# A change to a kernel

A Trainium2 kernel in raw Bass. Each change is traced through the code before it is run; then its result is given, and at the end why.

## The inputs

From the reference program:

~~~python
kernel_name = 'mk_flamingo_gated_d2_seqx_r8_11a623'
~~~

The reference program's inputs, by name, type and shape:

~~~text
x: float32 [16, 128, 128]
ctx_1024: float32 [16, 128, 128]
g_xattn: float32 [2]
g_ffn: float32 [2]
L0_xattn_Wq: float32 [128, 128]
L0_xattn_bq: float32 [128]
L0_xattn_Wk: float32 [128, 128]
L0_xattn_bk: float32 [128]
L0_xattn_Wv: float32 [128, 128]
L0_xattn_bv: float32 [128]
L0_xattn_Wo: float32 [128, 128]
L0_xattn_bo: float32 [128]
L0_ffn_router_w: float32 [128, 8]
L0_ffn_router_b: float32 [8]
L0_ffn_w1: float32 [8, 128, 1024]
L0_ffn_w2: float32 [8, 512, 128]
L1_xattn_w_q: float32 [128, 128]
L1_xattn_w_k: float32 [128, 128]
L1_xattn_w_v: float32 [128, 128]
L1_xattn_w_o: float32 [128, 128]
L1_ffn_W1: float32 [8, 128, 512]
L1_ffn_b1: float32 [8, 512]
L1_ffn_W2: float32 [8, 512, 128]
L1_ffn_b2: float32 [8, 128]
~~~

## The kernel

This version passes the check below. Parts that the changes do not touch are left out, as marked.

~~~python
import numpy as np
import concourse.bass as bass
from concourse import mybir
from contextlib import ExitStack
STOP = "end"
class Chain:
    def __init__(self, eng, sem):
        self.eng, self.sem, self.base, self.k, self.inside = eng, sem, 0, 0, None
    def link(self, ins):
        ins.then_inc(self.sem, 1)
        self.k += 1
        self.eng.wait_ge(self.sem, self.base + self.k)
    def enter(self, i, per):
        self.inside = (self.base + self.k, per)
        self.base, self.k = self.base + self.k + i * per, 0
    def leave(self, turns):
        start, per = self.inside
        assert self.k == per, (self.k, per)
        self.base, self.k, self.inside = start + per * turns, 0, None
class Lin:
    def __init__(self, j, a, b):
        self.j, self.a, self.b = j, a if j is not None else 0, b
    def __add__(self, n):
        return Lin(self.j, self.a, self.b + n)
    def __sub__(self, n):
        return self + -n
    def __mul__(self, n):
        return Lin(self.j, self.a * n, self.b * n)
    def value(self):
        return self.b if self.j is None else self.j * self.a + self.b
def wait(eng, sem, count):
    if isinstance(count, Lin):
        if count.b <= 0:
            assert count.j is None
            return
        count = count.value()
    elif count <= 0:
        return
    eng.wait_ge(sem, count)
FFN = (512, 512)
def build(nc, A, out):
    f32, bf16, i32 = mybir.dt.float32, mybir.dt.bfloat16, mybir.dt.int32
    ALU, ACT, AX = mybir.AluOpType, mybir.ActivationFunctionType, mybir.AxisListType.X
    ds = bass.ds
    NB, T, D = A["x"].shape
    H, HD = 16, 8
    NE = A["rw"].shape[1]
# ... lines 48 to 50 left out
    G, GB = 4, NB // 4
    GT = GB * T
    NTOK = NB * T
    K = NTOK // T + NE - 1
    KP = K + 1
    R = 4
    EPS = 1e-5
    NEWTON = 3
    ROUND = 1.5 * 2.0 ** 23
    PARTS = 3
    SK = PARTS * PARTS * HD
    HU = H // 2
    NU = 2 * NB
    VW = 32
    WARM = (26, 22, 30, 14, 44, 12, 4)
    ctx = ExitStack()
    def sb(name, shape, dt=f32):
        return ctx.enter_context(nc.sbuf_tensor(name, shape, dt))
    def sem(name):
        return ctx.enter_context(nc.semaphore(name))
    def bc(ap, at, n):
        shape = list(ap.shape)
        return ap.unsqueeze(at).broadcast_to(shape[:at] + [n] + shape[at:])
    def scratch(name, shape, dt=f32):
        return nc.dram_tensor(name, shape, dt, kind="Internal").ap()
    with ctx:
# ... lines 77 to 82 left out
        bank = [ctx.enter_context(nc.psum_tensor(f"bank{i}", [128, 512], f32)) for i in range(4)]
        pairA = ctx.enter_context(nc.psum_tensor("pairA", [128, 2, 512], f32))
        pairB = ctx.enter_context(nc.psum_tensor("pairB", [128, 2, 512], f32))
# ... lines 86 to 90 left out
        before = sb("before", [128, 128], bf16)
# ... lines 92 to 101 left out
        tg = sb("tg", [128, 4])
# ... lines 103 to 114 left out
        ctx_s = sb("ctx_s", [128, NB, D])
        big = sb("big", [128, NB, 128])
        ctxT = sb("ctxT", [128, NTOK])
        vals = sb("vals", [128, NB, D])
        vpad = sb("vpad", [128, 2, H, VW])
        qs = sb("qs", [SK, 2, H, 2 * T], bf16)
        ks = sb("ks", [SK, 2, H, 2 * T], bf16)
        prob = sb("prob", [128, 2, HU, T])
        negm = sb("negm", [128, 2, HU])
        mparts = sb("mparts", [128, 2, PARTS, HU], bf16)
        mrow = sb("mrow", [PARTS * HU, 2, T], bf16)
        osb = sb("osb", [128, 512])
        rl = sb("rl", [128, H])
        an = sb("an", [128, D])
        anT = sb("anT", [128, T])
# ... lines 130 to 142 left out
        parts = sb("parts", [128, G, PARTS, GT], bf16)
        res = sb("res", [128, 2, GT])
# ... lines 145 to 150 left out
        r16 = sb("r16", [128, 8, NB])
# ... lines 152 to 156 left out
        maxp = sb("maxp", [128, NB])
# ... lines 158 to 168 left out
        S = {}
        def s(name):
            if name not in S:
                S[name] = sem("s_" + name)
            return S[name]
        PE, DV, AC, SP, PO = [], [], [], [], []
        ch = {}
        def chain(eng, name):
            if name not in ch:
                ch[name] = Chain(eng, s("chain_" + name))
            return ch[name]
        MEAN, RSTD, NMR = (lnv[:, k, :] for k in (6, 3, 7))
        def stats(eng, b):
            return eng.bn_stats(st[:, b, :].rearrange("p a d -> p (a d)"), x[:, b, :].rearrange("p a d -> p (a d)"))
        def rstd(tag, last):
            def dve(eng):
                c = chain(eng, "dve")
                last(eng, c)
# ... lines 187 to 205 left out
        def normalise(tag, who):
            def dve(eng, b):
                return eng.tensor_scalar(xn[:, b, :], x[:, b, :], MEAN[:, b:b + 1], RSTD[:, b:b + 1], ALU.subtract, ALU.mult)
            def act(eng, b):
                return eng.activation(xn[:, b, :], x[:, b, :], ACT.Identity, bias=NMR[:, b:b + 1], scale=RSTD[:, b:b + 1])
# ... lines 211 to 216 left out
                def run(eng, mine=mine, name=name, one=one):
                    eng.wait_ge(s("rstd"), "abcd".index(tag) + 1)
                    for g in range(G):
                        for j in mine:
                            i = one(eng, g * GB + j)
                        i.then_inc(s(f"xn{name}"), 1)
                queue.append(run)
            def ready(eng, g):
                for name in sorted(set(who)):
                    eng.wait_ge(s(f"xn{name}"), before_[name] + g + 1)
            return ready
        def warm(eng, bank_, n):
            for _ in range(n):
                eng.matmul(bank_, onesb[:, :], fill_b[:, :], start=True, stop=True)
        def load_x(eng, g):
            eng.dma_start(x[:, g * GB:(g + 1) * GB, :], A["x"][g * GB:(g + 1) * GB].rearrange("b t d -> t b d")).then_inc(s(f"x_in{g}"), 16)
# ... lines 233 to 249 left out
        def loads_act(eng):
            for g in range(G // 2, G):
                load_x(eng, g)
            eng.dma_start(gates[:, :], A["gates"].broadcast_to((128, 4))).then_inc(s("gates"), 16)
            for g in range(G):
                eng.dma_start(ctx_s[:, g * GB:(g + 1) * GB, :], A["ctx"][g * GB:(g + 1) * GB].rearrange("b t d -> t b d")).then_inc(s(f"ctx{g}"), 16)
            eng.wait_ge(s("gates"), 16)
            eng.activation(tg[:, :], gates[:, :], ACT.Tanh).then_inc(s("tg"), 1)
        AC.append(loads_act)
        def consts(eng):
            eng.memset(onesb[:, :], 1.0)
            eng.memset(fill_b[:, :], 0.0).then_inc(s("fill"), 1)
            eng.memset(ident[:, :], 0.0).then_inc(s("c0"), 1)
            eng.wait_ge(s("c0"), 1)
            eng.affine_select(out=ident[:, :], in_=ident[:, :], compare_op=ALU.not_equal, fill=1.0,
                              base=0, pattern=[[-1, 128]], channel_multiplier=1).then_inc(s("ident"), 1)
            eng.memset(onehot_b[:, :, :], 0.0).then_inc(s("c0"), 1)
            eng.memset(onesf[:, :], 1.0)
            eng.memset(len_row[:, :], float(T))
            eng.wait_ge(s("c0"), 2)
            eng.affine_select(out=onehot_b[:, :, :], in_=onehot_b[:, :, :], compare_op=ALU.not_equal, fill=1.0,
                              base=0, pattern=[[1, NB], [-1, NB]], channel_multiplier=0).then_inc(s("onehot"), 1)
            eng.memset(before[:, :], 1.0)
            eng.memset(pick[:, :, :], 0.0)
            eng.iota(iota_e[:, :], pattern=[[1, NE]], base=0, channel_multiplier=0, allow_small_or_imprecise_dtypes=True)
# ... lines 275 to 284 left out
            for i in range(PARTS):
                eng.affine_select(out=pick[:, :, :], in_=pick[:, :, :], compare_op=ALU.not_equal, fill=1.0,
                                  base=-i * HU, pattern=[[-1, HU], [0, T]], channel_multiplier=1).then_inc(s("c0"), 1)
                eng.wait_ge(s("c0"), 4 + i)
            eng.tensor_copy(identb[:, :], ident[:, :])
            eng.memset(vpad[:, :, :, :], 0.0).then_inc(s("c0"), 1)
            eng.wait_ge(s("c0"), 4 + PARTS)
            eng.memset(vpad[:, :, :, HD:HD + 1], 1.0).then_inc(s("consts"), 1)
            eng.wait_ge(s("w1"), 16 * 9)
            eng.tensor_tensor(b2a[:, :], b2a[:, :], b2b[:, :], ALU.add).then_inc(s("b2pair"), 1)
# ... lines 295 to 298 left out
        def a_stats(eng, c):
            for b in range(NB):
                if b % GB == 0:
                    eng.wait_ge(s(f"x_in{b // GB}"), 16)
                i = stats(eng, slice(b, b + 1))
            c.link(i)
        rstd("a", a_stats)
        def a_weights(eng):
            eng.wait_ge(s("onehot"), 1)
            eng.tensor_tensor(ohr[:, :, :], onehot_b[:, :, :], bc(RSTD, 2, NB), ALU.mult).then_inc(s("ohr"), 1)
        DV.append(a_weights)
        def a_csum(eng):
            for g in range(G):
                eng.wait_ge(s("ctxT"), g + 1)
                i = eng.reduce_sum(sumsT[:, 1, g * GB:(g + 1) * GB], ctxT[:, g * GT:(g + 1) * GT].rearrange("p (b t) -> p b t", t=T), AX)
            i.then_inc(s("csum"), 1)
# ... lines 315 to 387 left out
        def a_pool(eng):
            eng.wait_ge(s("wvo"), 1)
            eng.wait_ge(s("xsum"), 1)
            eng.tensor_tensor(x[:, :, :], x[:, :, :], bc(bvo[:, :], 1, NB), ALU.add).then_inc(s("xb"), 1)
        PO.append(a_pool)
        def a_sp(eng):
            eng.wait_ge(s("band"), 1)
            eng.dma_start(band_d, band[:, :]).then_inc(s("band_d"), 16)
            eng.wait_ge(s("band_d"), 16)
            src = bass.AP(band_d.tensor, 0, [[1, T], [2 * T, NB], [1, T]])
            for g in range(G):
                eng.dma_start(big[:, g * GB:(g + 1) * GB, :], src[:, g * GB:(g + 1) * GB, :]).then_inc(s(f"C{g}"), 16)
        SP.append(a_sp)
        def k_act(eng):
            for g in range(G):
                eng.wait_ge(s("kr1"), g + 1)
                eng.activation(parts[:, g, 1, :], res[:, g % 2, :], ACT.Copy).then_inc(s("k2"), 1)
        AC.append(k_act)
        def k_dve(eng):
            def rest(g):
                eng.wait_ge(s("k2"), g + 1)
                eng.tensor_tensor(parts[:, g, 2, :], res[:, g % 2, :], parts[:, g, 1, :], ALU.subtract).then_inc(s("kp"), 1)
            for g in range(G):
                if g >= 2:
                    rest(g - 2)
                    eng.wait_ge(s("kp"), g - 1)
                eng.wait_ge(s("k1"), g + 1)
                eng.tensor_tensor(res[:, g % 2, :], bank[g], parts[:, g, 0, :], ALU.subtract).then_inc(s("kr1"), 1)
            rest(G - 2)
            rest(G - 1)
        DV.append(k_dve)
        def k_sp(eng):
            for g in range(G):
                eng.wait_ge(s("kp"), g + 1)
                for i in range(PARTS):
                    eng.dma_start(kstack_d[:, i, :, g * GT:(g + 1) * GT].rearrange("j p t -> p j t"), parts[:, g, :, :])\
                       .then_inc(s("kstack_d"), 16)
        SP.append(k_sp)
        def ctxmix_pe(eng):
            def mixed(g):
                eng.wait_ge(s("gt"), g + 1)
                if g >= 2:
                    eng.wait_ge(s("x1"), g - 1)
                for j in range(GB):
                    i = eng.matmul(bank[6 + g % 2][:, j * D:(j + 1) * D], gt[:, g % 2, j * T:(j + 1) * T], wvo[:, :], start=True, stop=True)
                i.then_inc(s("mix"), 1)
# ... lines 434 to 445 left out
        def ctxmix_act(eng):
            for g in range(G):
                eng.wait_ge(s("gtp"), g + 1)
                if g >= 2:
                    eng.wait_ge(s("mix"), g - 1)
                eng.activation(gt[:, g % 2, :], bank[4 + g % 2], ACT.Copy).then_inc(s("gt"), 1)
        AC.append(ctxmix_act)
        def ctxmix_dve(eng):
            eng.wait_ge(s("xb"), 1)
            for g in range(G):
                eng.wait_ge(s("mix"), g + 1)
                v = x[:, g * GB:(g + 1) * GB, :].rearrange("p b d -> p (b d)")
                eng.tensor_tensor(v, bank[6 + g % 2], v, ALU.add).then_inc(s("x1"), 1)
                eng.wait_ge(s("x1"), g + 1)
                for j in range(GB):
                    i = stats(eng, slice(g * GB + j, g * GB + j + 1))
            chain(eng, "dve").link(i)
        DV.append(ctxmix_dve)
        def finish(eng):
            eng.wait_ge(s("final"), 1)
            eng.dma_start(out.rearrange("b t d -> t b d"), x[:, :, :]).then_inc(s("out"), 16)
            eng.wait_ge(s("out"), 16)
        def done():
            def last(eng):
                eng.wait_ge(s("out"), 16)
            DV.append(lambda eng: chain(eng, "dve").link(eng.tensor_copy(lnv[:, 0, 0:1], ident[:, 0:1])))
            DV.append(lambda eng: eng.tensor_copy(lnv[:, 1, 0:1], ident[:, 0:1]).then_inc(s("final"), 1))
            SP.append(finish)
        def emit():
            with nc.Block() as block:
                for deco, steps in ((block.tensor, PE), (block.vector, DV), (block.scalar, AC), (block.sync, SP), (block.gpsimd, PO)):
                    def body(eng, steps=steps):
                        for f in steps:
                            f(eng)
                    deco(body)
# ... lines 481 to 486 left out
        def nearest(eng, c, dst, src):
            c.link(eng.tensor_scalar(dst, src, ROUND, None, ALU.add))
            c.link(eng.tensor_scalar(dst, dst, -ROUND, None, ALU.add))
        def values():
            def v_pe(eng):
                for g in range(G):
                    eng.wait_ge(s("xbT"), G)
                    if g >= 2:
                        eng.wait_ge(s("v"), g - 1)
                    for j in range(GB):
                        i = eng.matmul(bank[g % 2][:, j * 128:(j + 1) * 128], ctxT[:, g * GT + j * T:g * GT + (j + 1) * T], wv1[:, :],
                                       start=True, stop=True)
                    i.then_inc(s("vproj"), 1)
                eng.wait_ge(s("v"), G)
            PE.append(v_pe)
            def v_act(eng):
                for g in range(G):
                    eng.wait_ge(s("vproj"), g + 1)
                    eng.activation(vals[:, g * GB:(g + 1) * GB, :],
                                   bank[g % 2].rearrange("p (b d) -> p b d", b=GB), ACT.Copy).then_inc(s("v"), 1)
# ... lines 507 to 509 left out
            def pe(eng):
                eng.wait_ge(s("oh"), nth)
                eng.matmul(bank[3][:, 0:(NB + 1) * NE], before[:, :], ohb[:, :, :].rearrange("p b e -> p (b e)"), start=True, stop=False)
                for b in range(NB):
                    i = eng.matmul(bank[3][:, (b + 1) * NE:(NB + 1) * NE].rearrange("p (b e) -> p b e", e=NE), onesb[:, :],
                                   bc(ohb[:, b, :], 1, NB - b), start=False, stop=(b == NB - 1))
                i.then_inc(s("rank"), 1)
# ... lines 517 to 559 left out
            def pe2(eng):
                eng.wait_ge(s("hot"), nth)
                for b in range(NB):
                    i = eng.matmul(bank[4][:, 0:3 * KP], ohp[:, b, :], ohk[:, b, :, :].rearrange("p a k -> p (a k)"),
                                   start=(b == 0), stop=(b == NB - 1))
                i.then_inc(s("inv"), 1)
                warm(eng, bank[5], WARM[3])
            PE.append(pe2)
            def sp(eng):
                v = rows_d[tag].rearrange("(b t) d -> t b d", t=T)
                for g in range(G):
                    xn_ready(eng, g)
                    eng.dma_start(v[:, g * GB:(g + 1) * GB, :], xn[:, g * GB:(g + 1) * GB, :]).then_inc(s("rows_" + tag), 16)
            SP.append(sp)
        class Tile:
            def __init__(self, j, k):
                self.j, self.at = j, k
                self.k, self.r, self.turn = Lin(j, R, k), k % R, Lin(j, 1, k // R)
                self.first, self.last = (j is None and k == n for n in (0, K - 1))
                self.bank = k % 2
            def plus(self, d):
                return Tile(self.j, self.at + d)
        PEEL = R + 1
        TURNS = (K - PEEL) // R
        def tiles(step):
            def run(eng):
                for k in range(PEEL):
                    step(eng, Tile(None, k))
                with eng.Fori(0, TURNS) as j:
                    for k in range(PEEL, PEEL + R):
                        step(eng, Tile(j, k))
                for k in range(PEEL + TURNS * R, K):
                    step(eng, Tile(None, k))
            return run
# ... lines 594 to 597 left out
            def logits(g):
                eng.wait_ge(s("xbT"), g + 1)
                for b in range(g * GB, (g + 1) * GB):
                    i = eng.matmul(bank[6][:, b * NE:(b + 1) * NE], big[:, b, :], rw[:, :], start=True, stop=True)
                return i
# ... lines 603 to 613 left out
        def b_act(eng):
            for g in range(G):
                eng.wait_ge(s("xbTp"), g + 1)
                eng.wait_ge(s("gtp"), G)
                eng.activation(big[:, g * GB:(g + 1) * GB, :], bank[g % 2].rearrange("p (b t) -> p b t", b=GB), ACT.Copy)\
                   .then_inc(s("xbT"), 1)
            eng.wait_ge(s("shifted"), 1)
            eng.activation(lw[:, 1, :, :], lw[:, 0, :, :], ACT.Exp).then_inc(s("lexp"), 1)
        AC.append(b_act)
        def b_dve(eng):
# ... lines 624 to 626 left out
            c.link(eng.reduce_max(r16[:, 1, :], logit[:, :, :], AX))
            eng.tensor_tensor(lw[:, 0, :, :], logit[:, :, :], bc(r16[:, 1, :], 2, NE), ALU.subtract).then_inc(s("shifted"), 1)
            eng.wait_ge(s("consts"), 1)
            c.link(eng.tensor_tensor(oh[:, :, :], logit[:, :, :], bc(r16[:, 1, :], 2, NE), ALU.is_equal))
            c.link(eng.scalar_tensor_tensor(lw[:, 2, :, :], oh[:, :, :], -float(NE), bc(iota_e[:, :], 1, NB), ALU.mult, ALU.add))
            c.link(eng.tensor_reduce(r16[:, 2, :], lw[:, 2, :, :], AX, ALU.min))
            c.link(eng.tensor_scalar(r16[:, 3, :], r16[:, 2, :], float(NE), None, ALU.add))
            c.link(eng.tensor_tensor(oh[:, :, :], bc(iota_e[:, :], 1, NB), bc(r16[:, 3, :], 2, NE), ALU.is_equal))
            eng.tensor_copy(ohb[:, 0:NB, :], oh[:, :, :]).then_inc(s("oh"), 1)
            eng.wait_ge(s("lexp"), 1)
            c.link(eng.reduce_sum(r16[:, 4, :], lw[:, 1, :, :], AX))
            c.link(eng.reciprocal(r16[:, 5, :], r16[:, 4, :]))
            eng.tensor_scalar(maxp[:, :], r16[:, 5, :], tg[:, 2:3], None, ALU.mult)
        DV.append(b_dve)
        route("b", ready_b, values)
        def experts(tag, wts, steps):
            gated = steps == 1
            nth = "bd".index(tag) + 1
            CH = C0 if gated else C1
            UP = 2 * F0 if gated else F1
            WD = W0 if gated else W1
# ... lines 648 to 650 left out
            def ring(t, j):
                if gated:
                    return t.k, t.r, t.turn
                return t.k * 2 + j, (2 * t.r + j) % R, Lin(t.j, 2, (2 * t.at + j) // R)
            def weights(eng, t):
                for j in range(steps):
                    q, slot, use = ring(t, j)
                    e = eng.value_load(te_i[0:1, j, ds(t.k.value(), 1)], min_val=0, max_val=NE - 1)
                    wait(eng, n["yp"], q - R + 1)
                    eng.dma_start(wring[:, slot, 0:WD], wts[ds(e, 1)].rearrange("a p w -> (a p) w")).then_inc(w_in[slot], 16)
                    if not gated and j == 0:
                        wait(eng, n["y"], t.k - R + 1)
                        eng.dma_start(b2r[:, t.r, :], b2pair_d[ds(e, 1), :].broadcast_to((128, D))).then_inc(b2_in[t.r], 16)
            def sp(eng):
                eng.wait_ge(s("te"), nth)
                if not gated:
                    eng.wait_ge(s("b2pair_d"), 16)
                tiles(weights)(eng)
            SP.append(sp)
            def turn_over(eng, t):
                wait(eng, n["xT"], t.k)
                wait(eng, xt_in[t.r], (t.turn + 1) * 16)
                eng.transpose(bank[0][:, 0:T], xt[:, t.r, :], ident[:, :]).then_inc(n["xTp"], 1)
            def up(eng, t, j):
# ... lines 675 to 682 left out
                P = (pairA, pairB)[hb]
# ... lines 684 to 715 left out
            def act_step(eng, t):
                for j in range(steps):
                    q, slot, use = ring(t, j)
                    hb = t.bank if gated else j
                    P = (pairA, pairB)[hb]
# ... lines 721 to 735 left out
            def y_copy(eng, t):
                wait(eng, n["yp"], (t.k + 1) * steps)
                wait(eng, y_out[t.r], t.turn * 16)
                eng.activation(ysb[:, t.r, :], bank[1 + t.bank][:, 0:D], ACT.Copy).then_inc(n["y"], 1)
            AC.append(tiles(act_step))
            def y_add(eng, t):
                wait(eng, n["yp"], (t.k + 1) * steps)
                wait(eng, b2_in[t.r], (t.turn + 1) * 16)
                wait(eng, y_out[t.r], t.turn * 16)
                eng.tensor_tensor(ysb[:, t.r, :], bank[1 + t.bank][:, 0:D], b2r[:, t.r, :], ALU.add).then_inc(n["y"], 1)
            def xT(eng, t):
                wait(eng, n["xTp"], t.k + 1)
                wait(eng, n["h"], (t.k - 1) * steps)
                eng.tensor_copy(xtT[:, t.bank, :], bank[0][:, 0:T]).then_inc(n["xT"], 1)
            def dve_step(eng, t):
                if t.first:
                    xT(eng, t)
                for j in range(steps):
                    q, slot, use = ring(t, j)
                    hb = t.bank if gated else j
                    P = (pairA, pairB)[hb]
# ... lines 757 to 780 left out
            AHEAD = R - 1
            def gather(eng, t):
                wait(eng, n["xTp"], t.k - R + 1)
                eng.indirect_dma_start(out=xt[:, t.r, :], out_offset=None, in_=rows_d[tag],
                                       in_offset=bass.IndirectOffsetOnAxis(ap=inv_i[:, 0, t.at:t.at + 1], axis=0)).then_inc(xt_in[t.r], 16)
            def scatter(eng, t):
                wait(eng, n["y"], t.k + 1)
                eng.indirect_dma_start(out=back_d[tag], out_offset=bass.IndirectOffsetOnAxis(ap=inv_i[:, 1, t.at:t.at + 1], axis=0),
                                       in_=ysb[:, t.r, :], in_offset=None).then_inc(y_out[t.r], 16)
            def pool(eng):
                eng.wait_ge(s("gather"), nth)
                eng.wait_ge(s("rows_" + tag), 16 * G)
                every = [Tile(None, k) for k in range(K)]
                for t in every[:AHEAD]:
                    gather(eng, t)
                eng.wait_ge(s("scatter"), nth)
                for t in every:
                    if t.at + AHEAD < K:
                        gather(eng, every[t.at + AHEAD])
                    scatter(eng, t)
            PO.append(pool)
            def sp_back(eng):
                for r in range(R):
                    eng.wait_ge(y_out[r], 16 * ((K - r + R - 1) // R))
                v = back_d[tag][0:NTOK, :].rearrange("(b t) d -> t b d", t=T)
                for g in range(G):
                    eng.dma_start(ctx_s[:, g * GB:(g + 1) * GB, :], v[:, g * GB:(g + 1) * GB, :]).then_inc(s(f"back{g}"), 16)
            SP.append(sp_back)
        experts("b", A["wts0"], 1)
        def b_add(eng):
            for b in range(NB):
                if b % GB == 0:
                    eng.wait_ge(s(f"back{b // GB}"), 16)
                i = eng.scalar_tensor_tensor(x[:, b, :], ctx_s[:, b, :], maxp[:, b:b + 1], x[:, b, :], ALU.mult, ALU.add)
                if b % GB == GB - 1:
                    i.then_inc(s("x2"), 1)
                    eng.wait_ge(s("x2"), b // GB + 1)
                    for j in range(b - GB + 1, b + 1):
                        i = stats(eng, slice(j, j + 1))
            chain(eng, "dve").link(i)
        DV.append(b_add)
        if STOP == "B":
            DV.append(lambda eng: eng.wait_ge(s("x2"), G))
            SP.append(lambda eng: [eng.wait_ge(s("kstack_d"), 16 * G * PARTS)])
            done()
            emit()
            return
        rstd("c", lambda eng, c: None)
        ready_c = normalise("c", "DDAP")
        def q_pe(eng):
            eng.wait_ge(s("back0"), 16)
            warm(eng, bank[7], WARM[4])
            def product(g):
                eng.wait_ge(s("xcT"), g + 1)
                if g >= 2:
                    eng.wait_ge(s("qr1"), g - 1)
                eng.matmul(bank[2 + g % 2], wq1[:, :], big[:, g * GB:(g + 1) * GB, :].rearrange("p b t -> p (b t)"), start=True, stop=True)\
                   .then_inc(s("qproj"), 1)
            for g in range(G):
                ready_c(eng, g)
                if g >= 2:
                    eng.wait_ge(s("xcT"), g - 1)
                for j in range(GB):
                    i = eng.transpose(bank[g % 2][:, j * T:(j + 1) * T], xn[:, g * GB + j, :], ident[:, :])
                i.then_inc(s("xcTp"), 1)
                if g >= 1:
                    product(g - 1)
            product(G - 1)
            warm(eng, bank[7], WARM[5])
        PE.append(q_pe)
        QS = HD ** -0.5
        def q_act(eng):
            for g in range(G):
                eng.wait_ge(s("xcTp"), g + 1)
                eng.activation(big[:, g * GB:(g + 1) * GB, :].rearrange("p b t -> p (b t)"), bank[g % 2], ACT.Copy).then_inc(s("xcT"), 1)
                eng.wait_ge(s("qproj"), g + 1)
                eng.activation(parts[:, g, 0, :], bank[2 + g % 2], ACT.Copy, scale=QS).then_inc(s("q1"), 1)
                eng.wait_ge(s("qr1"), g + 1)
                eng.activation(parts[:, g, 1, :], res[:, g % 2, :], ACT.Copy).then_inc(s("q2"), 1)
        AC.append(q_act)
        def q_dve(eng):
            for g in range(G):
                eng.wait_ge(s("q1"), g + 1)
                if g >= 2:
                    eng.wait_ge(s("qp"), g - 1)
                eng.scalar_tensor_tensor(res[:, g % 2, :], bank[2 + g % 2], QS, parts[:, g, 0, :], ALU.mult, ALU.subtract).then_inc(s("qr1"), 1)
                eng.wait_ge(s("q2"), g + 1)
                eng.tensor_tensor(parts[:, g, 2, :], res[:, g % 2, :], parts[:, g, 1, :], ALU.subtract).then_inc(s("qp"), 1)
        DV.append(q_dve)
        BODY = 2 * GB
        LAG = 7
        class At:
            def __init__(self, j, turn, r):
                self.j, self.turn, self.r = j, Lin(j, 1, turn), r
                self.lo = BODY * turn + r
            def on(self, k):
                return self.j is not None or 0 <= self.lo - k < NU
            def unit(self, k):
                return Lin(self.j, BODY, self.lo - k)
            def batch(self, k):
                return Lin(self.j, BODY // 2, (self.lo - k) // 2)
            def half(self, k):
                return (self.r - k) % 2
            def pair(self, k):
                return ((self.r - k) // 2) % 2
        def units(step):
            def run(eng):
                for r in range(BODY):
                    step(eng, At(None, 0, r))
                with eng.Fori(0, NU // BODY - 1) as j:
                    for r in range(BODY):
                        step(eng, At(j, 1, r))
                for r in range(LAG):
                    step(eng, At(None, NU // BODY, r))
            return run
        def c_sp(eng):
            def write(g):
                eng.wait_ge(s("qp"), g + 1)
                for j in range(PARTS):
                    eng.dma_start(qstack_d[j, :, :, g * GT:(g + 1) * GT].rearrange("i p t -> p i t"), parts[:, g, :, :])\
                       .then_inc(s(f"qstack{g}"), 16)
            def load(pair, t_, d_):
                v = d_.rearrange("j i (d h) t -> (j i d) h t", h=H)
                eng.dma_start(t_[:, pair % 2, :, :], v[:, :, pair * 2 * T:(pair + 1) * 2 * T]).then_inc(s(f"qk{pair % 2}"), 16)
            eng.wait_ge(s("kstack_d"), 16 * PARTS * G)
            for pair in range(2):
                load(pair, ks, kstack_d)
            for g in range(G):
                write(g)
                if g == 0:
                    eng.wait_ge(s("qstack0"), 16 * PARTS)
                    for pair in range(2):
                        load(pair, qs, qstack_d)
            for pair in range(2, NB // 2):
                if pair % 2 == 0:
                    eng.wait_ge(s(f"qstack{pair // 2}"), 16 * PARTS)
                wait(eng, s("ST"), (pair - 1) * 4)
                load(pair, ks, kstack_d)
                load(pair, qs, qstack_d)
        SP.append(c_sp)
        def c_pe(eng):
            def heads(r):
                slot, off, u = (r // 4) % 2, ((r // 2) % 2) * T, r % 2
                return [(h, qs[:, slot, u * HU + h, off:off + T], ks[:, slot, u * HU + h, off:off + T]) for h in range(HU)]
            def step(eng, at):
                if at.on(1):
                    wait(eng, s("mparts"), at.unit(0))
                    wait(eng, s("mrow"), at.unit(1))
                    eng.transpose(mTp, mparts[:, at.half(1), :, :].rearrange("p i h -> p (i h)"), identb[:, :]).then_inc(s("mT"), 1)
                if at.on(0):
                    if at.r % 4 == 0:
                        wait(eng, s(f"qk{at.r // 4}"), (at.turn + 1) * 32)
                    wait(eng, s("mx"), at.unit(0))
                    for h, q_, k_ in heads(at.r):
                        i = eng.matmul(pairA[:, h // 4, (h % 4) * T:(h % 4 + 1) * T], q_, k_, start=True, stop=True)
                    i.then_inc(s("S"), 1)
                    if at.j is None and at.lo < 4:
                        warm(eng, bank[2], WARM[6])
                if at.on(1):
                    wait(eng, s("mrow"), at.unit(0))
                    wait(eng, s("P"), at.unit(1))
                    for h, q_, k_ in heads((at.r - 1) % BODY):
                        o = pairB[:, h // 4, (h % 4) * T:(h % 4 + 1) * T]
                        eng.matmul(o, k_, q_, start=True, stop=False)
                        i = eng.matmul(o, pick[:, h, :], mrow[:, at.half(1), :], start=False, stop=True)
                    i.then_inc(s("ST"), 1)
                if at.on(2):
                    u = at.half(2)
                    wait(eng, s("P"), at.unit(1))
                    if u == 0:
                        wait(eng, s("osb"), at.batch(2))
                        wait(eng, s("vp"), at.batch(0))
                    for h in range(HU):
                        hh = u * HU + h
                        i = eng.matmul(bank[1][32 * (hh % 4):32 * (hh % 4) + 32, (hh // 4) * T:(hh // 4 + 1) * T],
                                       vpad[:, at.pair(2), hh, :], prob[:, at.half(2), h, :], start=True, stop=True,
                                       tile_position=(0, 32 * (hh % 4)))
                    i.then_inc(s("O"), 1)
                if at.r % 2 == 0 and at.on(4):
                    wait(eng, s("osb"), at.batch(2))
                    wait(eng, s("an"), at.batch(4))
                    for j in range(4):
                        i = eng.transpose(bank[2][:, j * 128:(j + 1) * 128], osb[:, j * 128:(j + 1) * 128], ident[:, :])
                    i.then_inc(s("oT"), 1)
                if at.r % 2 == 1 and at.on(5):
                    wait(eng, s("an"), at.batch(3))
                    wait(eng, s("x3"), at.batch(5))
                    eng.transpose(bank[3][:, 0:T], an[:, :], ident[:, :]).then_inc(s("anTp"), 1)
                if at.r % 2 == 0 and at.on(6):
                    wait(eng, s("anT"), at.batch(4))
                    eng.matmul(bank[3][:, T:T + D], anT[:, :], wo1[:, :], start=True, stop=True).then_inc(s("proj"), 1)
            units(step)(eng)
        PE.append(c_pe)
        def c_act(eng):
            def step(eng, at):
                if at.on(1):
                    wait(eng, s("mT"), at.unit(0))
                    wait(eng, s("ST"), at.unit(2))
                    eng.activation(mrow[:, at.half(1), :], mTp, ACT.Copy).then_inc(s("mrow"), 1)
                if at.r % 2 == 0 and at.on(4):
                    wait(eng, s("O"), at.unit(2))
                    wait(eng, s("oT"), at.batch(4))
                    eng.activation(osb[:, :], bank[1], ACT.Copy).then_inc(s("osb"), 1)
                if at.on(1):
                    wait(eng, s("ST"), at.unit(0))
                    wait(eng, s("O"), at.unit(2))
                    eng.activation(prob[:, at.half(1), :, :].rearrange("p h t -> p (h t)"), pairB[:, :, :].rearrange("p a t -> p (a t)"), ACT.Exp)\
                       .then_inc(s("P"), 1)
                if at.r % 2 == 1 and at.on(5):
                    wait(eng, s("anTp"), at.batch(3))
                    wait(eng, s("proj"), at.batch(5))
                    eng.activation(anT[:, :], bank[3][:, 0:T], ACT.Copy).then_inc(s("anT"), 1)
            units(step)(eng)
        AC.append(c_act)
        def c_dve(eng):
            c = chain(eng, "dve")
            def step(eng, at):
                if at.on(0):
                    wait(eng, s("S"), at.unit(0) + 1)
                    m = negm[:, 0, :]
                    mp = mparts[:, at.half(0), :, :]
                    wait(eng, s("mT"), at.unit(1))
                    i = eng.reduce_max(m, pairA[:, :, :].rearrange("p a (h t) -> p (a h) t", t=T), AX)
                    i.then_inc(s("mx"), 1)
                    wait(eng, s("mx"), at.unit(0) + 1)
                    c.link(eng.tensor_scalar(mp[:, 0, :], m, -1.0, None, ALU.mult))
                    c.link(eng.scalar_tensor_tensor(negm[:, 1, :], m, -1.0, mp[:, 0, :], ALU.mult, ALU.subtract))
                    c.link(eng.tensor_copy(mp[:, 1, :], negm[:, 1, :]))
                    eng.tensor_tensor(mp[:, 2, :], negm[:, 1, :], mp[:, 1, :], ALU.subtract).then_inc(s("mparts"), 1)
                if at.r % 2 == 0 and at.on(4):
                    wait(eng, s("oT"), at.batch(2))
                    wait(eng, s("anTp"), at.batch(4))
                    v = bank[2].rearrange("p (h c) -> p h c", c=VW)
                    i = eng.reciprocal(rl[:, :], v[:, :, HD])
                    i.then_inc(s("rl"), 1)
                    wait(eng, s("rl"), at.batch(2))
                    eng.tensor_tensor(an[:, :].rearrange("p (h c) -> p h c", c=HD), v[:, :, 0:HD], bc(rl[:, :], 2, HD), ALU.mult)\
                       .then_inc(s("an"), 1)
                if at.r % 2 == 0 and at.on(6):
                    wait(eng, s("proj"), at.batch(4))
                    xb = x[:, ds(at.batch(6).value(), 1), :].rearrange("p a d -> p (a d)")
                    eng.tensor_tensor(xb, bank[3][:, T:T + D], xb, ALU.add).then_inc(s("x3"), 1)
                if at.r % 2 == 1 and at.on(7):
                    wait(eng, s("x3"), at.batch(7) + 1)
                    stats(eng, ds(at.batch(7).value(), 1)).then_inc(s("st_d"), 1)
            for r in range(BODY):
                step(eng, At(None, 0, r))
            with eng.Fori(0, G - 1) as j:
                c.enter(j, 3 * BODY)
                for r in range(BODY):
                    step(eng, At(j, 1, r))
            c.leave(G - 1)
            for r in range(LAG + 1):
                step(eng, At(None, NU // BODY, r))
        DV.append(c_dve)
        def c_pool(eng):
            eng.wait_ge(s("v"), G)
            def fill(turn, slot):
                b = turn * 2 + slot
                wait(eng, s("O"), (b - 1) * 2)
                eng.tensor_copy(vpad[:, slot, :, 0:HD], vals[:, ds(b.value(), 1), :].rearrange("p a (h d) -> p (a h) d", h=H))\
                   .then_inc(s("vp"), 1)
            fill(Lin(None, 0, 0), 0)
            fill(Lin(None, 0, 0), 1)
            with eng.Fori(0, NB // 2 - 1) as j:
                fill(Lin(j, 1, 1), 0)
                fill(Lin(j, 1, 1), 1)
        PO.append(c_pool)
        if STOP == "C":
            DV.append(lambda eng: eng.wait_ge(s("x3"), NB))
            done()
            emit()
            return
        rstd("d", lambda eng, c: eng.wait_ge(s("st_d"), NB))
        ready_d = normalise("d", "AAAP")
        def d_dve(eng):
# ... lines 1057 to 1071 left out
            nearest(eng, c, c_, a_)
            c.link(eng.tensor_tensor(d_, c_, a_, ALU.is_gt))
            c.link(eng.tensor_tensor(c_, c_, d_, ALU.subtract))
            c.link(eng.scalar_tensor_tensor(e_, c_, -float(NE), b_, ALU.mult, ALU.add))
            c.link(eng.tensor_tensor(oh[:, :, :], bc(iota_e[:, :], 1, NB), bc(e_, 2, NE), ALU.is_equal))
            eng.tensor_copy(ohb[:, 0:NB, :], oh[:, :, :]).then_inc(s("oh"), 1)
            eng.tensor_scalar(maxp[:, 0:1], tg[:, 3:4], 0.5, None, ALU.mult).then_inc(s("half_gate"), 1)
        DV.append(d_dve)
        route("d", ready_d)
        experts("d", A["wts1"], 2)
        def d_add(eng):
            eng.wait_ge(s("half_gate"), 1)
            for b in range(NB):
                if b % GB == 0:
                    eng.wait_ge(s(f"back{b // GB}"), 32)
                i = eng.scalar_tensor_tensor(x[:, b, :], ctx_s[:, b, :], maxp[:, 0:1], x[:, b, :], ALU.mult, ALU.add)
                if b % GB == GB - 1:
                    i.then_inc(s("x4"), 1)
        DV.append(d_add)
        def d_out(eng):
            o = out.rearrange("b t d -> t b d")
            for g in range(G):
                eng.wait_ge(s("x4"), g + 1)
                eng.dma_start(o[:, g * GB:(g + 1) * GB, :], x[:, g * GB:(g + 1) * GB, :]).then_inc(s("out"), 16)
            eng.wait_ge(s("out"), 16 * G)
        SP.append(d_out)
        emit()
_OUT = (16, 128, 128)
def kernel(x, ctx_1024, g_xattn, g_ffn, L0_xattn_Wq, L0_xattn_bq, L0_xattn_Wk, L0_xattn_bk, L0_xattn_Wv, L0_xattn_bv,
# ... lines 1101 to 1104 left out
    def rev(w):
        return w.reshape(*w.shape[:-1], 16, 8)[..., ::-1].reshape(w.shape)
    def dh(w):
        return w.reshape(128, 16, 8).transpose(0, 2, 1).reshape(128, 128)
    def rows(w):
        return w.reshape(8, -1, 128, 128).transpose(0, 2, 1, 3).reshape(8, 128, -1)
# ... lines 1111 to 1125 left out
    aps = {k: nc.dram_tensor("in_" + k, v.shape, mybir.dt.from_np(v.dtype), kind="ExternalInput").ap() for k, v in arrays.items()}
    out = nc.dram_tensor("out_x", _OUT, mybir.dt.float32, kind="ExternalOutput").ap()
# ... lines 1128 to 1131 left out
~~~

## The check

Each version is built for the chip and then run in the instruction-level simulator with its race detector on. The run must end, and the outputs must be finite and agree with the reference within bounds. A version can fail by a data race, a semaphore race, a deadlock, NaN or inf, wrong values, a read of memory that it has not written, or a refusal by the build. The simulator fills memory that was never written with NaN and refuses most reads of bytes that still belong to an earlier tile. The race detector takes semaphore waits and drains, with what follows from them, as order. Queue order serves between TensorE's matmuls and transposes, except in the row-tile case below; on another engine it does not order a compute instruction's write after an earlier compute instruction's read, whatever the distance. It also counts as data races, when nothing orders them, two engines on one PSUM bank and 32-partition quadrant, reads included; two matmuls from different row tiles of one tiling mode into one bank and quadrant; and two Pool instructions in which different Q7 cores both read or both write the same 16 partitions, the cores being counted from each operand's start partition. A wait on an engine's compute instruction covers its earlier compute instructions. Most reads of SBUF or PSUM bytes last written under another tensor's name are refused, padding included.

## Change 1, to the kernel above

~~~diff
--- before.py
+++ after.py
@@ -62,7 +62,7 @@
     HU = H // 2
     NU = 2 * NB
     VW = 32
-    WARM = (26, 22, 30, 14, 44, 12, 4)
+    WARM = (26, 22, 30, 14, 44, 0, 4)
     ctx = ExitStack()
     def sb(name, shape, dt=f32):
         return ctx.enter_context(nc.sbuf_tensor(name, shape, dt))
@@ -120,7 +120,8 @@
         qs = sb("qs", [SK, 2, H, 2 * T], bf16)
         ks = sb("ks", [SK, 2, H, 2 * T], bf16)
         prob = sb("prob", [128, 2, HU, T])
-        negm = sb("negm", [128, 2, HU])
+        maxi = sb("maxi", [128, 2, HU])
+        mrest = sb("mrest", [128, 2, HU])
         mparts = sb("mparts", [128, 2, PARTS, HU], bf16)
         mrow = sb("mrow", [PARTS * HU, 2, T], bf16)
         osb = sb("osb", [128, 512])
@@ -177,6 +178,7 @@
             if name not in ch:
                 ch[name] = Chain(eng, s("chain_" + name))
             return ch[name]
+        BY_DVE, BY_POOL = (0, 1), (2, 3)
         MEAN, RSTD, NMR = (lnv[:, k, :] for k in (6, 3, 7))
         def stats(eng, b):
             return eng.bn_stats(st[:, b, :].rearrange("p a d -> p (a d)"), x[:, b, :].rearrange("p a d -> p (a d)"))
@@ -636,7 +638,7 @@
             eng.wait_ge(s("lexp"), 1)
             c.link(eng.reduce_sum(r16[:, 4, :], lw[:, 1, :, :], AX))
             c.link(eng.reciprocal(r16[:, 5, :], r16[:, 4, :]))
-            eng.tensor_scalar(maxp[:, :], r16[:, 5, :], tg[:, 2:3], None, ALU.mult)
+            eng.tensor_scalar(maxp[:, :], r16[:, 5, :], tg[:, 2:3], None, ALU.mult).then_inc(s("maxp"), 1)
         DV.append(b_dve)
         route("b", ready_b, values)
         def experts(tag, wts, steps):
@@ -807,18 +809,33 @@
                     eng.dma_start(ctx_s[:, g * GB:(g + 1) * GB, :], v[:, g * GB:(g + 1) * GB, :]).then_inc(s(f"back{g}"), 16)
             SP.append(sp_back)
         experts("b", A["wts0"], 1)
-        def b_add(eng):
-            for b in range(NB):
-                if b % GB == 0:
-                    eng.wait_ge(s(f"back{b // GB}"), 16)
-                i = eng.scalar_tensor_tensor(x[:, b, :], ctx_s[:, b, :], maxp[:, b:b + 1], x[:, b, :], ALU.mult, ALU.add)
-                if b % GB == GB - 1:
-                    i.then_inc(s("x2"), 1)
-                    eng.wait_ge(s("x2"), b // GB + 1)
-                    for j in range(b - GB + 1, b + 1):
-                        i = stats(eng, slice(j, j + 1))
+        def gated_add(eng, sem_, gate):
+            c = chain(eng, "pool")
+            for g in range(G):
+                eng.wait_ge(s(f"back{g}"), 16 if gate.shape[1] == NB else 32)
+                mine = slice(g * GB + BY_POOL[0], g * GB + BY_POOL[-1] + 1)
+                got = ctx_s[:, mine, :]
+                if gate.shape[1] == NB:
+                    c.link(eng.tensor_tensor(got, got, bc(gate[:, mine], 2, D), ALU.mult))
+                else:
+                    c.link(eng.tensor_scalar(got, got, gate, None, ALU.mult))
+                eng.tensor_tensor(x[:, mine, :], x[:, mine, :], got, ALU.add).then_inc(sem_, 1)
+        def b_pool(eng):
+            eng.wait_ge(s("maxp"), 1)
+            gated_add(eng, s("x2P"), maxp[:, :])
+        PO.append(b_pool)
+        def b_dve2(eng):
+            for g in range(G):
+                eng.wait_ge(s(f"back{g}"), 16)
+                for b in (g * GB + j for j in BY_DVE):
+                    i = eng.scalar_tensor_tensor(x[:, b, :], ctx_s[:, b, :], maxp[:, b:b + 1], x[:, b, :], ALU.mult, ALU.add)
+                i.then_inc(s("x2D"), 1)
+                eng.wait_ge(s("x2D"), g + 1)
+                eng.wait_ge(s("x2P"), g + 1)
+                for j in range(GB):
+                    i = stats(eng, slice(g * GB + j, g * GB + j + 1))
             chain(eng, "dve").link(i)
-        DV.append(b_add)
+        DV.append(b_dve2)
         if STOP == "B":
             DV.append(lambda eng: eng.wait_ge(s("x2"), G))
             SP.append(lambda eng: [eng.wait_ge(s("kstack_d"), 16 * G * PARTS)])
@@ -850,22 +867,29 @@
         PE.append(q_pe)
         QS = HD ** -0.5
         def q_act(eng):
-            for g in range(G):
-                eng.wait_ge(s("xcTp"), g + 1)
-                eng.activation(big[:, g * GB:(g + 1) * GB, :].rearrange("p b t -> p (b t)"), bank[g % 2], ACT.Copy).then_inc(s("xcT"), 1)
-                eng.wait_ge(s("qproj"), g + 1)
-                eng.activation(parts[:, g, 0, :], bank[2 + g % 2], ACT.Copy, scale=QS).then_inc(s("q1"), 1)
-                eng.wait_ge(s("qr1"), g + 1)
-                eng.activation(parts[:, g, 1, :], res[:, g % 2, :], ACT.Copy).then_inc(s("q2"), 1)
+            for g in range(G + 2):
+                if g < G:
+                    eng.wait_ge(s("xcTp"), g + 1)
+                    eng.activation(big[:, g * GB:(g + 1) * GB, :].rearrange("p b t -> p (b t)"), bank[g % 2], ACT.Copy).then_inc(s("xcT"), 1)
+                if 1 <= g < G + 1:
+                    eng.wait_ge(s("qproj"), g)
+                    eng.activation(parts[:, g - 1, 0, :], bank[2 + (g - 1) % 2], ACT.Copy, scale=QS).then_inc(s("q1"), 1)
+                if 1 <= g - 1:
+                    eng.wait_ge(s("qr1"), g - 1)
+                    eng.activation(parts[:, g - 2, 1, :], res[:, g % 2, :], ACT.Copy).then_inc(s("q2"), 1)
         AC.append(q_act)
         def q_dve(eng):
-            for g in range(G):
-                eng.wait_ge(s("q1"), g + 1)
-                if g >= 2:
-                    eng.wait_ge(s("qp"), g - 1)
-                eng.scalar_tensor_tensor(res[:, g % 2, :], bank[2 + g % 2], QS, parts[:, g, 0, :], ALU.mult, ALU.subtract).then_inc(s("qr1"), 1)
+            def rest(g):
                 eng.wait_ge(s("q2"), g + 1)
                 eng.tensor_tensor(parts[:, g, 2, :], res[:, g % 2, :], parts[:, g, 1, :], ALU.subtract).then_inc(s("qp"), 1)
+            for g in range(G):
+                if g >= 2:
+                    rest(g - 2)
+                    eng.wait_ge(s("qp"), g - 1)
+                eng.wait_ge(s("q1"), g + 1)
+                eng.scalar_tensor_tensor(res[:, g % 2, :], bank[2 + g % 2], QS, parts[:, g, 0, :], ALU.mult, ALU.subtract).then_inc(s("qr1"), 1)
+            rest(G - 2)
+            rest(G - 1)
         DV.append(q_dve)
         BODY = 2 * GB
         LAG = 7
@@ -890,7 +914,7 @@
                 with eng.Fori(0, NU // BODY - 1) as j:
                     for r in range(BODY):
                         step(eng, At(j, 1, r))
-                for r in range(LAG):
+                for r in range(LAG + 1):
                     step(eng, At(None, NU // BODY, r))
             return run
         def c_sp(eng):
@@ -993,20 +1017,11 @@
             units(step)(eng)
         AC.append(c_act)
         def c_dve(eng):
-            c = chain(eng, "dve")
             def step(eng, at):
                 if at.on(0):
                     wait(eng, s("S"), at.unit(0) + 1)
-                    m = negm[:, 0, :]
-                    mp = mparts[:, at.half(0), :, :]
-                    wait(eng, s("mT"), at.unit(1))
-                    i = eng.reduce_max(m, pairA[:, :, :].rearrange("p a (h t) -> p (a h) t", t=T), AX)
-                    i.then_inc(s("mx"), 1)
-                    wait(eng, s("mx"), at.unit(0) + 1)
-                    c.link(eng.tensor_scalar(mp[:, 0, :], m, -1.0, None, ALU.mult))
-                    c.link(eng.scalar_tensor_tensor(negm[:, 1, :], m, -1.0, mp[:, 0, :], ALU.mult, ALU.subtract))
-                    c.link(eng.tensor_copy(mp[:, 1, :], negm[:, 1, :]))
-                    eng.tensor_tensor(mp[:, 2, :], negm[:, 1, :], mp[:, 1, :], ALU.subtract).then_inc(s("mparts"), 1)
+                    wait(eng, s("mparts"), at.unit(1))
+                    eng.reduce_max(maxi[:, at.half(0), :], pairA[:, :, :].rearrange("p a (h t) -> p (a h) t", t=T), AX).then_inc(s("mx"), 1)
                 if at.r % 2 == 0 and at.on(4):
                     wait(eng, s("oT"), at.batch(2))
                     wait(eng, s("anTp"), at.batch(4))
@@ -1023,6 +1038,26 @@
                 if at.r % 2 == 1 and at.on(7):
                     wait(eng, s("x3"), at.batch(7) + 1)
                     stats(eng, ds(at.batch(7).value(), 1)).then_inc(s("st_d"), 1)
+            units(step)(eng)
+        DV.append(c_dve)
+        def c_pool(eng):
+            c = chain(eng, "pool")
+            eng.wait_ge(s("v"), G)
+            def step(eng, at):
+                if at.on(0):
+                    wait(eng, s("mx"), at.unit(0) + 1)
+                    wait(eng, s("mT"), at.unit(1))
+                    m, rest, mp = maxi[:, at.half(0), :], mrest[:, at.half(0), :], mparts[:, at.half(0), :, :]
+                    eng.tensor_scalar(mp[:, 0, :], m, -1.0, None, ALU.mult)
+                    c.link(eng.tensor_scalar(rest, m, -1.0, None, ALU.mult))
+                    c.link(eng.tensor_tensor(rest, rest, mp[:, 0, :], ALU.subtract))
+                    c.link(eng.tensor_copy(mp[:, 1, :], rest))
+                    eng.tensor_tensor(mp[:, 2, :], rest, mp[:, 1, :], ALU.subtract).then_inc(s("mparts"), 1)
+                if at.r % 2 == 1 and at.on(1):
+                    b = at.batch(1)
+                    wait(eng, s("O"), (b - 1) * 2)
+                    eng.tensor_copy(vpad[:, at.pair(1), :, 0:HD], vals[:, ds(b.value(), 1), :].rearrange("p a (h d) -> p (a h) d", h=H))\
+                       .then_inc(s("vp"), 1)
             for r in range(BODY):
                 step(eng, At(None, 0, r))
             with eng.Fori(0, G - 1) as j:
@@ -1030,21 +1065,7 @@
                 for r in range(BODY):
                     step(eng, At(j, 1, r))
             c.leave(G - 1)
-            for r in range(LAG + 1):
-                step(eng, At(None, NU // BODY, r))
-        DV.append(c_dve)
-        def c_pool(eng):
-            eng.wait_ge(s("v"), G)
-            def fill(turn, slot):
-                b = turn * 2 + slot
-                wait(eng, s("O"), (b - 1) * 2)
-                eng.tensor_copy(vpad[:, slot, :, 0:HD], vals[:, ds(b.value(), 1), :].rearrange("p a (h d) -> p (a h) d", h=H))\
-                   .then_inc(s("vp"), 1)
-            fill(Lin(None, 0, 0), 0)
-            fill(Lin(None, 0, 0), 1)
-            with eng.Fori(0, NB // 2 - 1) as j:
-                fill(Lin(j, 1, 1), 0)
-                fill(Lin(j, 1, 1), 1)
+            step(eng, At(None, NU // BODY, 0))
         PO.append(c_pool)
         if STOP == "C":
             DV.append(lambda eng: eng.wait_ge(s("x3"), NB))
@@ -1075,23 +1096,27 @@
             c.link(eng.scalar_tensor_tensor(e_, c_, -float(NE), b_, ALU.mult, ALU.add))
             c.link(eng.tensor_tensor(oh[:, :, :], bc(iota_e[:, :], 1, NB), bc(e_, 2, NE), ALU.is_equal))
             eng.tensor_copy(ohb[:, 0:NB, :], oh[:, :, :]).then_inc(s("oh"), 1)
-            eng.tensor_scalar(maxp[:, 0:1], tg[:, 3:4], 0.5, None, ALU.mult).then_inc(s("half_gate"), 1)
+            eng.tensor_scalar(maxp[:, 0:1], tg[:, 3:4], 0.5, None, ALU.mult).then_inc(s("maxp"), 1)
         DV.append(d_dve)
         route("d", ready_d)
         experts("d", A["wts1"], 2)
         def d_add(eng):
-            eng.wait_ge(s("half_gate"), 1)
-            for b in range(NB):
-                if b % GB == 0:
-                    eng.wait_ge(s(f"back{b // GB}"), 32)
-                i = eng.scalar_tensor_tensor(x[:, b, :], ctx_s[:, b, :], maxp[:, 0:1], x[:, b, :], ALU.mult, ALU.add)
-                if b % GB == GB - 1:
-                    i.then_inc(s("x4"), 1)
+            eng.wait_ge(s("maxp"), 2)
+            for g in range(G):
+                eng.wait_ge(s(f"back{g}"), 32)
+                for b in (g * GB + j for j in BY_DVE):
+                    i = eng.scalar_tensor_tensor(x[:, b, :], ctx_s[:, b, :], maxp[:, 0:1], x[:, b, :], ALU.mult, ALU.add)
+                i.then_inc(s("x4D"), 1)
         DV.append(d_add)
+        def d_pool(eng):
+            eng.wait_ge(s("maxp"), 2)
+            gated_add(eng, s("x4P"), maxp[:, 0:1])
+        PO.append(d_pool)
         def d_out(eng):
             o = out.rearrange("b t d -> t b d")
             for g in range(G):
-                eng.wait_ge(s("x4"), g + 1)
+                eng.wait_ge(s("x4D"), g + 1)
+                eng.wait_ge(s("x4P"), g + 1)
                 eng.dma_start(o[:, g * GB:(g + 1) * GB, :], x[:, g * GB:(g + 1) * GB, :]).then_inc(s("out"), 16)
             eng.wait_ge(s("out"), 16 * G)
         SP.append(d_out)
~~~

### Trace

1. Hunks in order:
 - `WARM[5]` goes from 12 to 0, for a warm-up run on `bank[7]` at the end of `q_pe`.
 - SBUF `negm` is replaced by `maxi` and `mrest`, each [128, 2, 8] fp32.
 - `BY_DVE` and `BY_POOL` split each group of four batches.
 - `maxp` in `b_dve` now increments semaphore `maxp`.
 - `b_add` becomes `b_pool` plus `b_dve2`: `x`, `ctx_s`, `maxp`, `x2P`, `x2D`, chain `pool`.
 - `q_act` and `q_dve` are software-pipelined: `parts`, `res`, `big`, banks 0 to 3, semaphores `xcT`, `q1`, `qr1`, `q2`, `qp`.
 - The tail of `units` is one step longer.
 - `c_dve` keeps `reduce_max`; the split of the maximum into parts moves to `c_pool`, beside the `vpad` fills.
 - `d_add` is split between DVE and Pool; `d_out` waits on `x4D` and `x4P`.

2. `warm(eng, bank[7], 0)` emits nothing. Nothing reads a warm-up result. `negm` has 64 B per partition, and two such tensors replace it, so growth is 64 B and no space sum is needed.

3. `gated_add`, stage b. Pool waits `maxp` 1, then for g=0 `back0` 16. It multiplies `ctx_s[:, 2:4, :]` in place by `bc(gate[:, 2:4], 2, 128)`, shape [128, 2, 128], links, and adds into `x[:, 2:4, :]`. DVE takes batches 0 and 1. Do earlier readers of `x` still hold it? `sp_back` waits all `y_out`, scatters follow gathers, gathers wait `rows_b` 64, and those DMAs follow `xn_ready`. So `back0` carries every normalise read. `b_dve2` waits `x2D` and `x2P` at g+1 before `stats` reads all four batches. All operands are SBUF fp32, so the ban on Pool in PSUM is not touched.

4. Stage d: `maxp` reaches 2. Pool's reads of `maxp` in stage b precede `x2P`, which DVE awaited long before it rewrites `maxp[:, 0:1]`. `gate.shape[1]` is 1, so `back{g}` is awaited at 32. `d_out` waits both add semaphores per group. The lines `eng.wait_ge(s("x4D"), g + 1)` and `eng.wait_ge(s("x4P"), g + 1)` close it.

5. Chain `pool`: four links in stage b. Each `c_pool` step has three links, so 8 steps give 24. `c.enter(j, 3 * BODY)` uses 24, and `leave` asserts 24 against 24. No mismatch.

6. `c_pool` against DVE and PE, step lo. DVE waits `mparts` lo-1 before writing `maxi[half]`, so Pool's unit lo-2 has been read. Pool waits `mx` lo+1 and `mT` lo-1, so the transpose of unit lo-2 has read that `mparts` half. Is the write of `mrest[half]` ordered after the last read at step lo-2? `mx` lo+1 follows DVE's wait on `mparts` lo-1, which is that reader's increment: ordered. Inside a step, `mp[:, 0, :]` has no increment, but the following link covers it.

7. `vpad` fills happen at odd r: lo=1 fills batch 0, lo=3 batch 1, lo=7 batch 3; the loop gives 4 to 15; the extra step with r=0 fills nothing. Total 16. Fill b waits `O` 2b-2, so slot b%2 is free. PE at lo=2b+2 waits `vp` b+1; Pool produces it at its step 2b+1, needing `mx` 2b+2 from DVE, which needs `S` 2b+2 from PE step 2b+1. No cycle. The tail step r=7 has lo=39, where `on(1)` and all later lags fail their bounds, so it is empty.

8. DVE without the chain: is `rl` rewritten before `an` has read it? The reciprocal for batch b waits `anTp` b, and that transpose waited `an` b. Ordered.

9. `q_act` by hand:
 - g=0: `xcT` 1.
 - g=1: `xcT` 2, wait `qproj` 1, `q1` 1.
 - g=2: `xcT` 3, `qproj` 2, `q1` 2, wait `qr1` 1, `q2` 1 from `res[0]`.
 - g=3: `xcT` 4, then wait `qproj` 3, read `bank[2]` for `q1` 3, wait `qr1` 2, `q2` 2.
 - g=4: `q1` 4, `q2` 3. g=5: `q2` 4.
 
 DVE: `qr1` 1 and 2; at g=2 `rest(0)` gives `qp` 1, then wait `q1` 3, then the read of `bank[2]` giving `qr1` 3; at g=3 likewise with `bank[3]`. PE `product(2)` needs `xcT` 3 and `qr1` 1; `product(3)` needs `xcT` 4 and `qr1` 2. Every wait is met, so there is no deadlock. `res[0]` is rewritten after `q2` 1 and `qp` 1: ordered.

10. Which later PE writes land on banks 2 and 3, and what orders them after the last reads? In `c_pe` step 0, `on(1)` fails. PE waits `qk0` at 32, and the `mx` wait has count 0 and is skipped. After the S matmuls it runs `warm(eng, bank[2], WARM[6])`, four matmuls into `bank[2]`. The last readers there are ACT's `q1` 3 and DVE's `qr1` 3, of group 2.

11. What does PE know at that point?
 - From `product(3)`: `qr1` 2 and `xcT` 4.
 - In the old ACT loop, `xcT` 4 came after g=2's `eng.wait_ge(s("qr1"), g + 1)`, that is `qr1` 3. So `xcT` 4 carried both reads of `bank[2]`.
 - In the new loop, `xcT` 4 comes at the top of g=3, before ACT's own `bank[2]` read for group 2, and after only `qr1` 1. That order is gone.

12. Does `qk0` restore it? Its `qs` load is issued by SP right after `write(0)`, which waits `qp` 1, and after `qstack0` 48. `qp` 1 now comes from `rest(0)` in DVE's g=2, which precedes the group-2 read of `bank[2]`. `write(1)` and its `qp` 2 are issued after this load. The ks loads wait only `kstack_d`. Nothing else is awaited by PE; `ready_c` concerns `xn`, written before. So neither `q1` 3 nor `qr1` 3 is implied.

13. Step 1's warm-up waits `mx` 1, whose reduce is behind all of `q_dve`; but a DVE increment covers earlier ones only from there on. Step 0 stays exposed. DMA latency makes real overlap unlikely, yet latency is not order. The Trainium skill's PSUM page says accesses by two engines to one bank and quadrant must be kept apart by semaphores, readers included.

14. Other banks: `bank[0]` and `bank[1]` copies finish by `xcT` 4; `bank[3]` is first written at step 5, behind `mx`. They close.

15. Weighing: the split adds, the Pool chain and the fills are ordered. The one fault is the unordered PE write to `bank[2]` in `c_pe` step 0 against ACT's and DVE's group-2 reads, absent from semaphore order on every schedule. The forecast is a reported data race on that PSUM bank, with no earlier deadlock or bad value found.

Verdict before the run: it fails with a data race (chance of passing: 10 in 100).

### Result

The version failed with a data race.

~~~text
PsumBankConflict: PSUM bank conflict (core 0): PE WRITE(bank2) and the earlier Activation READ(bank2) both use PSUM bank 2, partitions 0-31, and nothing orders them: the earlier instruction is Activation instruction #101 and engine PE is only synchronized with Activation instructions through #100.
Prior Instruction I-3149 : ACT Activation wait:S[s_qproj]>=3 out=[dt.bfloat16@parts_set+3072:[[6144, 128], [1, 512]]] in=[dt.float32@bank2_set:[[512, 128], [1, 512]], 0, 0.3535533905932738, 0] func=ActivationFunctionType.Copy  update:S[s_q1]++1
Current Instruction I-695 :  PE Matmult out=[dt.float32@bank2_set:[[512, 128], [1, 512]]] in=[dt.bfloat16@fill_b_set:[[512, 128], [1, 512]], dt.bfloat16@onesb_set:[[128, 128], [1, 128]]] start_tensor_calc=True stop_tensor_calc=True tile_size=(128, 128) tile_position=(0, 0) 
~~~

## Trying a fix

Steps 10 to 12 found it. The PE write is the `WARM[6]` matmul on `bank[2]`. The Activation read, with `s_qproj`>=3 and `s_q1`++1, is the group-2 copy, instruction #101. PE is synchronized only through #100, `xcT` 4. PE needs a wait covering both engines' reads.

~~~diff
--- before.py
+++ after.py
@@ -865,4 +865,5 @@
             product(G - 1)
             warm(eng, bank[7], WARM[5])
+            eng.wait_ge(s("qr1"), G)
         PE.append(q_pe)
         QS = HD ** -0.5
~~~

`qr1` at 4 follows DVE's reads of `bank[2]` and `bank[3]`, and DVE waited `q1` 4 before its last one, so ACT's reads are covered too. The wait stands after `product(3)`, and the remaining ACT and DVE steps need only `qproj` 4 and each other, so no cycle arises. Semaphore totals and space are unchanged. The remaining risk is a second fault in the later Pool split or gated adds that the first stop hid. Chance of passing: 86 in 100.

The patched version passed the check.

The run confirms that the wait removes the reported conflict and that no hidden second fault stops the check; the patched version was not run on a chip. It cures the fault by real order. It orders slightly more than needed: `qr1` 3 directly before the `bank[2]` warm-up in `c_pe` would do. Given up is the overlap of the first S matmuls with the `q_act` and `q_dve` reads of PSUM for groups 2 and 3. The placement with `qr1` 3 was not run. The pipelined loops stay.

## Why change 1 failed

Before the change, `xcT` 4 followed ACT's wait for `qr1` 3, so it covered ACT's and DVE's reads alike.

The rule is the checker's, and the Trainium skill's PSUM page says the same of the chip: two engines on one bank and quadrant at the same time collide without arbitration, and colliding reads return wrong data. A late read would also find the warm-up's zeros. A chip is exposed; whether the DMA delay prevents overlap was not measured.

The trace in hindsight. The forecast was right, by the real cause. Steps 10 to 12 decided it, and they hold.

The message names the ACT read only. The DVE read in step 10 lies on the same missing order but was not reported. The failing run does not settle all of steps 3 to 8; the patched version, which keeps those lines unchanged, supports their closing in the simulator only. Step 13's remark that overlap is unlikely is an estimate, not run. Step 3 leans in part on `normalise` and `route`, which are partly left out, and step 14 does not place `mTp`, whose definition is left out.

To carry over. When a loop on one engine is software-pipelined, list the later accesses, to PSUM or SBUF, that relied on an increment from the old loop, and check which earlier accesses that increment still follows; include warm-up matmuls whose results nobody reads.
